# A change to a kernel

A Trainium2 kernel in raw Bass. Each change is traced through the code before it is run; then its result is given, and at the end why.

## The inputs

From the reference program:

~~~python
kernel_name = 'mk_decoder_postln_d2_seqx_r4_f53d2a'
~~~

The reference program's inputs, by name, type and shape:

~~~text
x: float32 [16, 128, 512]
ctx_2048: float32 [16, 128, 512]
pos_BxS2: int32 [16, 128]
itok_BxS_4096_4607: int32 [16, 128]
mask_BxS2_bk0: bool [16, 128]
L0_attn_A_log: float32 [512, 16]
L0_attn_x_proj_w: float32 [32, 512]
L0_attn_x_proj_b: float32 [32]
L0_attn_dt_proj_w: float32 [512, 512]
L0_attn_dt_proj_b: float32 [512]
L0_attn_out_proj_w: float32 [512, 512]
L0_attn_out_proj_b: float32 [512]
L0_xattn_Wq: float32 [2048, 512]
L0_xattn_Wk: float32 [512, 512]
L0_xattn_Wv: float32 [512, 512]
L0_xattn_Wo: float32 [512, 2048]
L0_xattn_q_norm_w: float32 [128]
L0_xattn_k_norm_w: float32 [128]
L0_ffn_W_g: float32 [2048, 512]
L0_ffn_W_u: float32 [2048, 512]
L0_ffn_W_d: float32 [512, 2048]
L1_attn_Wq: float32 [512, 512]
L1_attn_Wk: float32 [128, 512]
L1_attn_Wv: float32 [128, 512]
L1_attn_Wo: float32 [512, 512]
L1_xattn_norm_w: float32 [512]
L1_xattn_wq: float32 [512, 512]
L1_xattn_wk: float32 [512, 512]
L1_xattn_wv: float32 [512, 512]
L1_xattn_wo: float32 [512, 512]
L1_xattn_wg: float32 [512, 512]
L1_ffn_gate_w: float32 [64, 512]
L1_ffn_mask_up_w: float32 [8, 512, 8]
L1_ffn_gate_proj_w: float32 [8, 352, 512]
L1_ffn_up_proj_w: float32 [8, 352, 512]
L1_ffn_down_proj_w: float32 [8, 512, 352]
L1_ffn_inv_map: int32 [8, 8]
~~~

## The kernel

This version passes the check below. Parts that the changes do not touch are left out, as marked.

~~~python
import concourse.bass as bass
from concourse import mybir
from contextlib import ExitStack
F32 = mybir.dt.float32
BF16 = mybir.dt.bfloat16
I32 = mybir.dt.int32
U8 = mybir.dt.uint8
ALU = mybir.AluOpType
ACT = mybir.ActivationFunctionType
AX = mybir.AxisListType
P = 128
SEQS = 16
# ... lines 13 to 45 left out
class WeightLoader:
# ... lines 47 to 53 left out
    def add(self, dram, high, low, func=ACT.Copy):
        n = dram.shape[1]
        for a in range(0, n, self.WIDTH):
            b = min(n, a + self.WIDTH)
            self.chunks.append((dram[:, a:b], high[:, a:b], None if low is None else low[:, a:b], func))
    def sync(self, sp, low_done, first=0, last=None):
        for c, (src, _, low, _) in list(enumerate(self.chunks))[first:last]:
# ... lines 61 to 64 left out
    def scalar(self, act, first=0, last=None):
# ... lines 66 to 68 left out
    def vector(self, eng, low_done, first=0, last=None):
        if first:
            eng.wait_ge(low_done, first)
        for c, (src, high, low, _) in list(enumerate(self.chunks))[first:last]:
            eng.wait_ge(self.high_done, c + 1)
            if low is None:
                eng.sem_inc(low_done, 1)
            else:
                eng.tensor_tensor(low, self.stage[c % self.N][:, 0:src.shape[1]], high,
# ... lines 78 to 91 left out
class LayerNorm:
# ... lines 93 to 121 left out
    def vector_end(self, dve, s):
        dve.wait_ge(self.power.sem, self.power.at(s))
        dve.tensor_scalar(self.fr.X[:, s, :], self.r[:, :], self.mv[:, 0:1], self.rstd[:, 0:1],
                          ALU.subtract, ALU.mult).then_inc(self.steps.sem, 1)
        dve.wait_ge(self.steps.sem, self.steps.at(s, 5))
# ... lines 127 to 130 left out
class QuarterNorm:
# ... lines 132 to 160 left out
    def vector_end(self, dve, q):
        dve.wait_ge(self.power.sem, self.power.at(q))
        for s in range(self.QS):
            X = self.fr.X[:, self.QS * q + s, :]
            dve.tensor_scalar(X, X, self.mv[:, s, 0:1], self.rstd[:, s:s + 1], ALU.subtract, ALU.mult).then_inc(self.normed.sem, 1)
# ... lines 166 to 189 left out
def stage_ffn(fr, w_g, w_u, w_d):
    nc = fr.nc
    H = w_g.shape[1] // KB
    CH = 4
    CW = H // CH
    with ExitStack() as st:
# ... lines 196 to 204 left out
        ln = LayerNorm(fr, st, "f")
# ... lines 206 to 234 left out
        low = Count(fr, "f_low", CH)
# ... lines 236 to 257 left out
        def _(dve):
# ... lines 259 to 287 left out
            def low_part(s, c):
                j = c % 2
                dve.wait_ge(high.sem, high.at(s, c + 1))
                dve.tensor_tensor(pTl[j][:, :], ps_t[j][:, :], pTh[j][:, :], ALU.subtract).then_inc(low.sem, 1)
            def end(s):
                dve.wait_ge(down.sem, down.at(s))
                ln.vector(dve, s, ps_o[:, :], out_read.sem)
            def turn(s, p, first=False, last=False, last_x=False):
                for c in range(CH):
                    product(s, c, p)
                    if not first or c >= 1:
                        low_part(*((s, c - 1) if c else (s - 1, CH - 1)))
                    if c == 0 and not last_x:
                        pre_statistics(s + 2)
                    if c == 1 and not first:
                        end(s - 1)
                    if c == 2 and not first:
                        ln.vector_end(dve, s - 1)
# ... lines 306 to 314 left out
            low_part(SEQS - 1, CH - 1)
            end(SEQS - 1)
            ln.vector_end(dve, SEQS - 1)
# ... lines 318 to 353 left out
        def _(pe):
# ... lines 355 to 376 left out
            def project(s, c, first):
                j = c % 2
                pe.wait_ge(low.sem, low.at(s, c + 1))
# ... lines 380 to 402 left out
def stage_moe(fr, w_router, w_groups, inv_map, expert_id, part_mask, out):
# ... lines 404 to 413 left out
    with ExitStack() as st:
        ln = QuarterNorm(fr, st, "m")
# ... lines 416 to 593 left out
        def _(dve):
# ... lines 595 to 699 left out
            def groups(g, j, first=False, last=False):
                for q in range(TQ):
                    for b in range(IB):
# ... lines 703 to 714 left out
                        if b == 0 and q >= 2 and last:
                            ln.vector_end(dve, q - 2)
# ... lines 717 to 728 left out
            ln.vector_end(dve, TQ - 2)
# ... lines 730 to 733 left out
            ln.vector_end(dve, TQ - 1)
        @block.tensor
        def _(pe):
# ... lines 737 to 768 left out
            def up(g, q, b, j, first):
# ... lines 770 to 775 left out
                for h, (ps, kind) in enumerate(((ps_g, "gate"), (ps_u, "up"))):
# ... lines 777 to 779 left out
                    for k in range(KB):
                        high, low = part(wh[j], kind)[:, k, cols], part(wlo[j], kind)[:, k, cols]
                        pe.matmul(out, high, xTh[:, k, tok], start=False, stop=False)
                        pe.matmul(out, high, xTl[:, k, tok], start=False, stop=False)
                        mm = pe.matmul(out, low, xTh[:, k, tok], start=False, stop=(k == KB - 1))
                mm.then_inc(up_done.sem, 1)
            def down_tile(g, q, t, j, first):
# ... lines 787 to 791 left out
                for b in range(IB):
                    high, low = aTh[q % 2][:, b, t * P:(t + 1) * P], aTl[q % 2][:, b, t * P:(t + 1) * P]
                    pe.matmul(ps_d[t % 2][:, :], high, part(wh[j], "down")[:, b, :], start=(b == 0), stop=False)
                    pe.matmul(ps_d[t % 2][:, :], high, part(wlo[j], "down")[:, b, :], start=False, stop=False)
                    mm = pe.matmul(ps_d[t % 2][:, :], low, part(wh[j], "down")[:, b, :], start=False, stop=(b == IB - 1))
# ... lines 797 to 924 left out
def stage_xattn(fr, positions, freqs, norms, ctxT, wq, wk, wv, wo, tables):
# ... lines 926 to 929 left out
    with ExitStack() as st:
# ... lines 931 to 940 left out
        ln = LayerNorm(fr, st, "a")
# ... lines 942 to 955 left out
        qTh, qTl = (fr.sb(f"a_qT{n}", [P, 16, P], BF16, st) for n in "hl")
# ... lines 957 to 1089 left out
        def _(act):
# ... lines 1091 to 1098 left out
            def turned_high(n, g, j):
                if g == 0:
                    return
                for c in (2 * g - 2, 2 * g - 1):
# ... lines 1103 to 1107 left out
                    else:
                        act.activation(qTh[:, 4 * (c - QC):4 * (c - QC) + 4, :].rearrange("p h t -> p (h t)"), src,
# ... lines 1110 to 1163 left out
        def _(dve):
# ... lines 1165 to 1168 left out
            def turned_low(n, g, j):
                if g == 0:
                    return
                for c in (2 * g - 2, 2 * g - 1):
                    dve.wait_ge(t_high.sem, t_high.at(n, c + 1))
                    src = ps_t[c % 2][:, :]
                    if c < QC:
                        cols = slice(c * P, (c + 1) * P)
                        dve.tensor_tensor(kTl[j][:, :, cols], src.rearrange("p (h t) -> p h t", h=4),
                                          kTh[j][:, :, cols], ALU.subtract).then_inc(t_low.sem, 1)
                    else:
                        h = slice(4 * (c - QC), 4 * (c - QC) + 4)
                        dve.tensor_tensor(qTl[:, h, :].rearrange("p h t -> p (h t)"), src,
                                          qTh[:, h, :].rearrange("p h t -> p (h t)"), ALU.subtract).then_inc(t_low.sem, 1)
# ... lines 1183 to 1211 left out
            def maxima(s, g, p):
                dve.wait_ge(scored.sem, scored.at(s, g + 1))
                if g or late(s, 1):
                    dve.wait_ge(shifted.sem, shifted.at(s, g) if g else shifted.at(s - 1))
                dve.tensor_reduce(top[:, :], ps_s[:, :, :].rearrange("p b (h t) -> p (b h) t", h=2), AX.X, ALU.max).then_inc(topped.sem, 1)
                dve.wait_ge(topped.sem, topped.at(s, g + 1))
                dve.wait_ge(power.sem, power.at(s, QC + g + 1))
                dve.scalar_tensor_tensor(shift[:, :], top[:, :], -1.0, qscale[p][:, 4 * g:4 * g + 4],
                                         ALU.mult, ALU.mult).then_inc(shifted.sem, 1)
# ... lines 1221 to 1237 left out
            def end(s):
                dve.wait_ge(out_done.sem, out_done.at(s))
                ln.vector(dve, s, ps_o[:, :], out_read.sem)
            def turn(s, p, first=False, last=False, last_x=False):
                for g in range(4):
                    maxima(s, g, p)
# ... lines 1244 to 1248 left out
                    if not last:
                        turned_low(s + 1, g, 1 - p)
                        chunks(s + 1, g, 1 - p)
                    if g == 2 and not first:
                        ln.vector_end(dve, s - 1)
# ... lines 1254 to 1256 left out
                    if g == 1 and not first:
                        end(s - 1)
            for j in range(2):
                x_low_part(j, j)
            for g in range(4):
                turned_low(0, g, 0)
# ... lines 1263 to 1266 left out
            end(SEQS - 1)
            ln.vector_end(dve, SEQS - 1)
        @block.tensor
        def _(pe):
# ... lines 1271 to 1311 left out
            def scores(s, g, p):
# ... lines 1313 to 1315 left out
                for h in range(GH):
                    q = 4 * g + h
                    mm = three(ps_s[:, h // 2, (h % 2) * 256:(h % 2 + 1) * 256], (qTh[:, q, :], qTl[:, q, :]),
# ... lines 1319 to 1379 left out
def following(s, g, p):
    return (s, g + 1, p) if g < 3 else (s + 1, 0, 1 - p)
def pipeline(turn, eng):
    turn(0, 0, first=True)
# ... lines 1384 to 1389 left out
class HeadCore:
    GH, HW = 4, 32
    def __init__(self, fr, st, tag, key_groups, scale):
        self.fr, self.KG, self.SCALE = fr, key_groups, scale
        sb, ps = fr.sb, fr.ps
        self.qTh = [sb(f"{tag}_qTh{j}", [P, 4, P], BF16, st) for j in range(2)]
        self.qTl = [sb(f"{tag}_qTl{j}", [P, 4, P], BF16, st) for j in range(2)]
# ... lines 1397 to 1412 left out
        self.q_ready = Count(fr, f"{tag}_qready")
# ... lines 1414 to 1421 left out
        self.low = Count(fr, f"{tag}_low", 4)
# ... lines 1423 to 1428 left out
    def scores(self, pe, s, g, p, bias):
        if g == 0:
            pe.wait_ge(self.k_ready.sem, self.k_ready.at(s))
            pe.wait_ge(self.q_ready.sem, self.q_ready.at(s))
# ... lines 1433 to 1437 left out
        mm = three(pe, out, (self.qTh[p][:, g, :], self.qTl[p][:, g, :]),
# ... lines 1439 to 1441 left out
    def turn_probs(self, pe, s, g):
        pe.wait_ge(self.exps.sem, self.exps.at(s, g + 1))
        if g >= 2 or late(s, 1):
            pe.wait_ge(self.low.sem, self.low.at(s, g - 1) if g >= 2 else self.low.at(s - 1, g + 3))
# ... lines 1446 to 1448 left out
    def values(self, pe, s, g, p):
        pe.wait_ge(self.low.sem, self.low.at(s, g + 1))
# ... lines 1451 to 1477 left out
    def maxima(self, dve, s, g):
        dve.wait_ge(self.scored.sem, self.scored.at(s, g + 1))
        if g or late(s, 1):
            dve.wait_ge(self.shifted.sem, self.shifted.at(s, g) if g else self.shifted.at(s - 1))
        dve.tensor_reduce(self.top[:, :], self.ps_s[g % 2][:, :].rearrange("p (h t) -> p h t", h=4), AX.X,
                          ALU.max).then_inc(self.topped.sem, 1)
        dve.wait_ge(self.topped.sem, self.topped.at(s, g + 1))
        if g >= 2 or late(s, 1):
            dve.wait_ge(self.exps.sem, self.exps.at(s, g - 1) if g >= 2 else self.exps.at(s - 1, g + 3))
        dve.tensor_scalar(self.shift[g % 2][:, :], self.top[:, :], -self.SCALE, None, ALU.mult).then_inc(self.shifted.sem, 1)
    def low_part(self, dve, s, g):
        dve.wait_ge(self.high.sem, self.high.at(s, g + 1))
        dve.tensor_tensor(self.pTl[g % 2][:, :, :].rearrange("p h t -> p (h t)"), self.ps_t[g % 2][:, :],
                          self.pTh[g % 2][:, :, :].rearrange("p h t -> p (h t)"), ALU.subtract).then_inc(self.low.sem, 1)
# ... lines 1492 to 1500 left out
def stage_bitattn(fr, w_q, w_k, w_v, w_o, rope, causal):
    nc = fr.nc
    NQ, NK = 512, 128
    with ExitStack() as st:
        ln = LayerNorm(fr, st, "b")
        core = HeadCore(fr, st, "b", 1, HeadCore.HW ** -0.5)
# ... lines 1507 to 1532 left out
        ps_x = fr.ps("b_psx", [P, 512], F32, st)
# ... lines 1534 to 1548 left out
        q_high = Count(fr, "b_qhigh")
# ... lines 1550 to 1579 left out
        def _(act):
# ... lines 1581 to 1583 left out
            def copy_x(n, j):
                act.wait_ge(x_turned.sem, x_turned.at(n))
                act.activation(xT[j][:, :, :].rearrange("p k t -> p (k t)"), ps_x[:, 0:256].bitcast(BF16), ACT.Copy).then_inc(xT_ready.sem, 1)
# ... lines 1587 to 1589 left out
            def turned_high(n, j):
                act.wait_ge(q_turned.sem, q_turned.at(n))
                act.activation(core.qTh[j][:, :, :].rearrange("p g t -> p (g t)"), ps_x[:, :], ACT.Copy).then_inc(q_high.sem, 1)
# ... lines 1593 to 1598 left out
            def turn(s, p, first=False, last=False, last_x=False):
                for g in range(4):
                    core.high_part(act, s, g)
                    if g < 3 or not last:
                        core.exponentials(act, *following(s, g, p))
# ... lines 1604 to 1608 left out
                    if g == 1 and not first:
                        act.wait_ge(o_turned.sem, o_turned.at(s - 1))
                        act.activation(oT[:, :, :].rearrange("p k t -> p (k t)"), ps_x[:, 0:256].bitcast(BF16), ACT.Copy).then_inc(oT_ready.sem, 1)
# ... lines 1612 to 1620 left out
                copy_x(n, n)
            values(0, 0)
            turned_high(0, 0)
            core.exponentials(act, 0, 0, 0)
            pipeline(turn, act)
            qo.scalar(act, SEQS - 1)
            act.wait_ge(o_turned.sem, o_turned.at(SEQS - 1))
            act.activation(oT[:, :, :].rearrange("p k t -> p (k t)"), ps_x[:, 0:256].bitcast(BF16), ACT.Copy).then_inc(oT_ready.sem, 1)
        @block.vector
        def _(dve):
            n = [0]
            def step(ins):
                ins.then_inc(prep, 1)
                n[0] += 1
            dve.wait_ge(loaded, 96)
            step(dve.memset(ones[:, :], 1.0))
            for k, (a, size) in enumerate(zip(starts, sizes)):
                step(dve.tensor_reduce(wsum[:, k:k + 1], W[:, a:a + size], AX.X, ALU.add, apply_absolute_value=True))
            step(dve.tensor_copy(mask[:, :], maskf[:, :]))
            dve.wait_ge(wtotal, 1)
            for k, size in enumerate(sizes):
                ins = dve.tensor_scalar(sw[:, k:k + 1], ps_q[:, k:k + 1], 1.0 / (size * P), 1e-5, ALU.mult, ALU.add)
            step(ins)
            dve.wait_ge(prep, n[0])
            step(dve.reciprocal(rsw[:, :], sw[:, :]))
            step(dve.memset(invo[:, :], 0.0))
            assert n[0] == 9, n
            dve.wait_ge(prep, n[0])
            for k, (a, size) in enumerate(zip(starts, sizes)):
                step(dve.tensor_scalar(W[:, a:a + size], W[:, a:a + size], rsw[:, k:k + 1], 1.0, ALU.mult, ALU.min))
                dve.wait_ge(prep, n[0])
                step(dve.tensor_scalar(W[:, a:a + size], W[:, a:a + size], -1.0, ROUND, ALU.max, ALU.add))
            def quantize_x(k, j):
                if late(k, 1):
                    dve.wait_ge(qx.steps.sem, qx.steps.at(k - 1))
                if late(k, 2):
                    dve.wait_ge(scaled.sem, scaled.at(k - 2))
                qx.vector(dve, k, fr.X[:, k, :], inv[:, j:j + 1])
            def rotate(k, j):
                dve.wait_ge(qx.steps.sem, qx.steps.at(k, 2))
                if late(k, 2):
                    dve.wait_ge(core.v_ready.sem, core.v_ready.at(k - 2))
                dve.tensor_scalar(sc[j][:, :], sw[:, :], inv[:, j:j + 1], None, ALU.mult).then_inc(scaled.sem, 1)
                dve.wait_ge(scaled.sem, scaled.at(k))
                for src, m, r, heads, col, part, done, turned in (
                        (ps_q, qm, qr, 16, 0, 1, q_mul, q_turned), (ps_k, km, kr, 4, 1, 2, k_mul, k_turned)):
                    width = 32 * heads
                    dve.wait_ge(proj.sem, proj.at(k, part))
                    if late(k, 1):
                        dve.wait_ge(turned.sem, turned.at(k - 1))
                    dve.scalar_tensor_tensor(m[:, :], src[:, 0:width], sc[j][:, col:col + 1], table[:, 0, 0:width], ALU.mult, ALU.mult)
                    sv, rv, tv = (v.rearrange("p (h d) -> p h d", h=heads) for v in
                                  (src[:, 0:width], r[:, :], table[:, 1, 0:width]))
                    dve.scalar_tensor_tensor(rv[:, :, 0:16], sv[:, :, 16:32], sc[j][:, col:col + 1], tv[:, :, 0:16], ALU.mult, ALU.mult)
                    dve.scalar_tensor_tensor(rv[:, :, 16:32], sv[:, :, 0:16], sc[j][:, col:col + 1], tv[:, :, 16:32],
                                             ALU.mult, ALU.mult).then_inc(done.sem, 1)
            def values(k, j):
                dve.wait_ge(v_high.sem, v_high.at(k))
                dve.scalar_tensor_tensor(core.vl[j][:, :], ps_k[:, NK:2 * NK], sc[j][:, 2:3], core.vh[j][:, :],
                                         ALU.mult, ALU.subtract).then_inc(core.v_ready.sem, 1)
            def turned_low(k, j):
                dve.wait_ge(q_high.sem, q_high.at(k))
                dve.tensor_tensor(core.qTl[j][:, :, :].rearrange("p g t -> p (g t)"), ps_x[:, :],
                                  core.qTh[j][:, :, :].rearrange("p g t -> p (g t)"), ALU.subtract).then_inc(core.q_ready.sem, 1)
                dve.wait_ge(k_high.sem, k_high.at(k))
                for g in range(4):
                    rows = slice(32 * g, 32 * g + 32)
                    a = dve.tensor_tensor(core.kdl[j][rows, 0, g, :], ps_k[rows, 0:P], core.kdh[j][rows, 0, g, :], ALU.subtract)
                a.then_inc(core.k_ready.sem, 1)
            def output(s, p):
                core.divide(dve, s, p)
                dve.wait_ge(core.o_ready.sem, core.o_ready.at(s))
                if late(s, 1):
                    dve.wait_ge(qo.steps.sem, qo.steps.at(s - 1))
                    dve.wait_ge(oscaled.sem, oscaled.at(s - 1))
                qo.vector(dve, s, core.o[:, :], invo[:, :])
            def end(s):
                if late(s, 1):
                    dve.wait_ge(ln.steps.sem, ln.steps.at(s - 1))
                dve.tensor_scalar(osc[:, :], invo[:, :], sw[:, 3:4], None, ALU.mult).then_inc(oscaled.sem, 1)
# ... lines 1701 to 1724 stand in the diff
            values(0, 0)
            turned_low(0, 0)
            core.maxima(dve, 0, 0)
# ... lines 1728 to 1733 stand in the diff
                pe.wait_ge(qx.steps.sem, qx.steps.at(n))
                if late(n, 2):
                    pe.wait_ge(core.q_ready.sem, core.q_ready.at(n - 1))
                elif n == 1:
                    pe.wait_ge(xT_ready.sem, xT_ready.at(0))
                out = ps_x[:, 0:256].bitcast(BF16)
                for k in range(KB):
                    mm = pe.transpose(out[:, k * P:(k + 1) * P], qx.q[:, k * P:(k + 1) * P], fr.identb[:, :])
                mm.then_inc(x_turned.sem, 1)
            def project(n, j):
                pe.wait_ge(xT_ready.sem, xT_ready.at(n))
                if late(n, 3):
                    pe.wait_ge(out_read.sem, out_read.at(n - 3))
                elif late(n, 1):
                    pe.wait_ge(q_mul.sem, q_mul.at(n - 1))
                for k in range(KB):
                    mm = pe.matmul(ps_q[:, :], xT[j][:, k, :], wq[:, k, :], start=(k == 0), stop=(k == KB - 1))
                mm.then_inc(proj.sem, 1)
                if late(n, 1):
                    pe.wait_ge(core.k_ready.sem, core.k_ready.at(n - 1))
                for c, w in enumerate((wk, wv)):
                    for k in range(KB):
                        mm = pe.matmul(ps_k[:, c * NK:(c + 1) * NK], xT[j][:, k, :], w[:, k, :], start=(k == 0), stop=(k == KB - 1))
                mm.then_inc(proj.sem, 1)
            def turn_rows(n):
                pe.wait_ge(q_rot.sem, q_rot.at(n))
                if late(n, 2):
                    pe.wait_ge(oT_ready.sem, oT_ready.at(n - 2))
                else:
                    pe.wait_ge(xT_ready.sem, 2)
                for k in range(4):
                    mm = pe.transpose(ps_x[:, k * P:(k + 1) * P], qr[:, k * P:(k + 1) * P], fr.ident[:, :])
                mm.then_inc(q_turned.sem, 1)
                pe.wait_ge(k_rot.sem, k_rot.at(n))
                pe.wait_ge(core.v_ready.sem, core.v_ready.at(n))
                pe.transpose(ps_k[:, 0:P], kr[:, :], fr.ident[:, :]).then_inc(k_turned.sem, 1)
            def turn_output(s):
                pe.wait_ge(qo.steps.sem, qo.steps.at(s))
                pe.wait_ge(xT_ready.sem, min(s + 3, SEQS) if isinstance(s, int) else xT_ready.at(s + 2))
                out = ps_x[:, 0:256].bitcast(BF16)
                for k in range(KB):
                    mm = pe.transpose(out[:, k * P:(k + 1) * P], qo.q[:, k * P:(k + 1) * P], fr.identb[:, :])
                mm.then_inc(o_turned.sem, 1)
            def branch(s):
                pe.wait_ge(oT_ready.sem, oT_ready.at(s))
                pe.wait_ge(q_mul.sem, min(s + 3, SEQS) if isinstance(s, int) else q_mul.at(s + 2))
                for k in range(KB):
                    mm = pe.matmul(ps_q[:, :], oT[:, k, :], wo[:, k, :], start=(k == 0), stop=(k == KB - 1))
                mm.then_inc(out_done.sem, 1)
            def causal_mask(out, j):
                pe.matmul(out, fr.identb[:, :], mask[:, :], start=True, stop=False)
            def turn(s, p, first=False, last=False, last_x=False):
                for g in range(4):
                    if g < 3 or not last:
                        core.scores(pe, *following(s, g, p), causal_mask)
                    core.turn_probs(pe, s, g)
                    if g:
                        core.values(pe, s, g - 1, p)
                    elif not first:
                        core.values(pe, s - 1, 3, 1 - p)
                    if g == 0 and not last:
                        project(s + 1, 1 - p)
                    if g == 1 and not first:
                        turn_output(s - 1)
                    if g == 2 and not last:
                        turn_rows(s + 1)
                    if g == 2 and not first:
                        branch(s - 1)
                    if g == 3 and not last_x:
                        turn_x(s + 2)
            pe.wait_ge(prep, 6)
            pe.matmul(ps_q[:, 0:4], ones[:, :], wsum[:, :], start=True, stop=True).then_inc(wtotal, 1)
            pe.wait_ge(wdone, 4)
            turn_x(0)
            turn_x(1)
            project(0, 0)
            turn_rows(0)
            core.scores(pe, 0, 0, 0, causal_mask)
            pipeline(turn, pe)
            core.values(pe, SEQS - 1, 3, 1)
            turn_output(SEQS - 1)
            branch(SEQS - 1)
def stage_memory(fr, ctxT, w_q, w_k, w_v, w_o, w_g, norm, mask_row, mask_col):
    nc = fr.nc
    EPS = 1e-6
    with ExitStack() as st:
        ln = LayerNorm(fr, st, "c")
        core = HeadCore(fr, st, "c", 4, 1.0)
# ... lines 1822 to 1845 left out
        nTh = [fr.sb(f"c_nTh{j}", [P, KB * P], BF16, st) for j in range(2)]
        nTl = [fr.sb(f"c_nTl{j}", [P, KB * P], BF16, st) for j in range(2)]
# ... lines 1848 to 1854 left out
        ps_x = fr.ps("c_psx", [P, 512], F32, st)
# ... lines 1856 to 1866 left out
        n_high = Count(fr, "c_nhigh")
        n_low = Count(fr, "c_nlow")
# ... lines 1869 to 1876 left out
        q_high = Count(fr, "c_qhigh")
# ... lines 1878 to 1930 left out
        def _(act):
# ... lines 1932 to 1961 left out
                act.wait_ge(proj.sem, proj.at(n, 4))
                if late(n, 2):
                    act.wait_ge(out_gated.sem, out_gated.at(n - 2))
                act.activation(gate[j][:, :], ps_p[1][:, :], ACT.Tanh, scale=0.5).then_inc(g_tanh.sem, 1)
            def keys_high(n, j):
                act.wait_ge(k_turned.sem, k_turned.at(n))
                act.wait_ge(core.diag.sem, 4)
                for h in range(4):
                    rows = slice(32 * h, 32 * h + 32)
                    a = act.activation(core.kdh[j][rows, :, h, :], ps_x[rows, :].rearrange("p (c t) -> p c t", c=4), ACT.Copy)
                a.then_inc(k_high.sem, 1)
            def turn(s, p, first=False, last=False, last_x=False):
                for g in range(4):
                    core.high_part(act, s, g)
                    if g < 3 or not last:
                        core.exponentials(act, *following(s, g, p))
                    if g == 0:
                        if not last:
                            keys(s + 1, 1 - p)
                        if not last_x:
                            squares(s + 2)
                            context_high(s + 2, p)
                        if not first:
                            high(oTh[:, :], ps_x[:, :], o_turned, s - 1, o_high)
                    if g == 1 and not last:
                        keys_high(s + 1, 1 - p)
                        queries(s + 1, 1 - p)
                    if g == 2 and not last:
                        high(core.qTh[1 - p][:, :, :].rearrange("p g t -> p (g t)"), ps_x[:, :], q_turned, s + 1, q_high)
                        gates(s + 1, 1 - p)
                    if g == 3 and not last_x:
                        high(nTh[p][:, :], ps_x[:, :], n_turned, s + 2, n_high)
            for n in range(2):
                context_high(n, n)
                squares(n)
            for n in range(2):
                high(nTh[n][:, :], ps_x[:, :], n_turned, n, n_high)
            keys(0, 0)
            queries(0, 0)
            gates(0, 0)
            keys_high(0, 0)
            high(core.qTh[0][:, :, :].rearrange("p g t -> p (g t)"), ps_x[:, :], q_turned, 0, q_high)
            core.exponentials(act, 0, 0, 0)
            pipeline(turn, act)
            high(oTh[:, :], ps_x[:, :], o_turned, SEQS - 1, o_high)
        @block.vector
        def _(dve):
            dve.wait_ge(loaded, 48)
            dve.tensor_copy(mcol[:, :], mcol_i[:, :].bitcast(U8)).then_inc(masks, 1)
            dve.tensor_scalar(mrow[:, :, :].rearrange("p s t -> p (s t)"), mrow_i[:, :].bitcast(U8), 1e30, -1e30, ALU.mult, ALU.add).then_inc(masks, 4)
            wl.vector(dve, wlow)
            def norm_mean(n):
                dve.wait_ge(squared.sem, squared.at(n))
                if late(n, 1):
                    dve.wait_ge(power.sem, power.at(n - 1))
                dve.tensor_scalar(sse[:, :], ssq[:, :], 1.0 / D, EPS, ALU.mult, ALU.add).then_inc(mean_e.sem, 1)
            def norm_apply(n):
                dve.wait_ge(power.sem, power.at(n))
                if late(n, 1):
                    dve.wait_ge(n_turned.sem, n_turned.at(n - 1))
                dve.scalar_tensor_tensor(xn[:, :], fr.X[:, n, :], rstd[:, 0:1], normw[:, :], ALU.mult, ALU.mult).then_inc(xn_ready.sem, 1)
            def low(dst, src, high, before, at, done):
                dve.wait_ge(before.sem, before.at(at))
                dve.tensor_tensor(dst, src, high, ALU.subtract).then_inc(done.sem, 1)
            def values(n, j):
                dve.wait_ge(v_high.sem, v_high.at(n))
                dve.scalar_tensor_tensor(core.vl[j][:, :], ps_p[1][:, :], mv[j][:, 0:1], core.vh[j][:, :],
                                         ALU.mult, ALU.subtract).then_inc(core.v_ready.sem, 1)
            def keys_low(n, j):
                dve.wait_ge(k_high.sem, k_high.at(n))
                for h in range(4):
                    rows = slice(32 * h, 32 * h + 32)
                    a = dve.tensor_tensor(core.kdl[j][rows, :, h, :], ps_x[rows, :].rearrange("p (c t) -> p c t", c=4),
                                          core.kdh[j][rows, :, h, :], ALU.subtract)
                a.then_inc(core.k_ready.sem, 1)
            def end(s, p):
                dve.wait_ge(out_done.sem, out_done.at(s))
                if late(s, 1):
                    dve.wait_ge(out_free.sem, out_free.at(s - 1))
                dve.wait_ge(g_tanh.sem, g_tanh.at(s))
                dve.scalar_tensor_tensor(gated[:, :], gate[p][:, :], 1.0, ps_p[0][:, :], ALU.add, ALU.mult).then_inc(out_gated.sem, 1)
                dve.wait_ge(out_gated.sem, out_gated.at(s))
                ln.vector(dve, s, gated[:, :], out_free.sem, 0.5)
                ln.vector_end(dve, s)
            def turn(s, p, first=False, last=False, last_x=False):
                for g in range(4):
                    if g < 3 or not last:
                        core.maxima(dve, *following(s, g, p)[:2])
                    if g == 0:
                        if not first:
                            core.divide(dve, s - 1, 1 - p)
                        if not last:
                            values(s + 1, 1 - p)
                        if not last_x:
                            norm_mean(s + 2)
                        if not first:
                            low(oTl[:, :], ps_x[:, :], oTh[:, :], o_high, s - 1, o_low)
                    if g == 1:
                        core.low_part(dve, s, g)
                    if g == 1 and not first:
                        end(s - 1, 1 - p)
                    if g == 1 and not last:
                        keys_low(s + 1, 1 - p)
                    if g == 2 and not last:
                        low(core.qTl[1 - p][:, :, :].rearrange("p g t -> p (g t)"), ps_x[:, :],
                            core.qTh[1 - p][:, :, :].rearrange("p g t -> p (g t)"), q_high, s + 1, core.q_ready)
                    if g == 2 and not last_x:
                        norm_apply(s + 2)
                    if g == 3 and not last_x:
                        low(nTl[p][:, :], ps_x[:, :], nTh[p][:, :], n_high, s + 2, n_low)
                    if g != 1:
                        core.low_part(dve, s, g)
            for n in range(2):
                norm_mean(n)
                norm_apply(n)
            for n in range(2):
                low(nTl[n][:, :], ps_x[:, :], nTh[n][:, :], n_high, n, n_low)
            values(0, 0)
            keys_low(0, 0)
            low(core.qTl[0][:, :, :].rearrange("p g t -> p (g t)"), ps_x[:, :],
                core.qTh[0][:, :, :].rearrange("p g t -> p (g t)"), q_high, 0, core.q_ready)
            core.maxima(dve, 0, 0)
            pipeline(turn, dve)
            core.divide(dve, SEQS - 1, 1)
            low(oTl[:, :], ps_x[:, :], oTh[:, :], o_high, SEQS - 1, o_low)
            end(SEQS - 1, 1)
        @block.tensor
        def _(pe):
            def product(out, a, w, done):
                for k in range(KB):
                    cols = slice(k * P, (k + 1) * P)
                    mm = three(pe, out, (a[0][:, cols], a[1][:, cols]), (w[0][:, k, :], w[1][:, k, :]), k == 0, k == KB - 1)
                mm.then_inc(done.sem, 1)
            def turn_rows(rows, done):
                for k in range(KB):
                    mm = pe.transpose(ps_x[:, k * P:(k + 1) * P], rows[:, k * P:(k + 1) * P], fr.ident[:, :])
                mm.then_inc(done.sem, 1)
            def keys(n, j):
                pe.wait_ge(c_low.sem, c_low.at(n))
                if late(n, 1):
                    pe.wait_ge(g_tanh.sem, g_tanh.at(n - 1))
                product(ps_p[0][:, :], (cTh[j], cTl[j]), weights["k"], proj)
            def values(n, j):
                product(ps_p[1][:, :], (cTh[j], cTl[j]), weights["v"], proj)
            def queries(n, j):
                pe.wait_ge(n_low.sem, n_low.at(n))
                if late(n, 2):
                    pe.wait_ge(out_gated.sem, out_gated.at(n - 2))
                pe.wait_ge(k_row.sem, k_row.at(n))
                product(ps_p[0][:, :], (nTh[j], nTl[j]), weights["q"], proj)
            def gates(n, j):
                pe.wait_ge(core.v_ready.sem, core.v_ready.at(n))
                product(ps_p[1][:, :], (nTh[j], nTl[j]), weights["g"], proj)
            def turn_keys(n):
                pe.wait_ge(k_row.sem, k_row.at(n))
                if late(n, 2):
                    pe.wait_ge(o_low.sem, o_low.at(n - 2))
                else:
                    pe.wait_ge(n_low.sem, n_low.at(1))
                turn_rows(krow, k_turned)
            def turn_queries(n):
                pe.wait_ge(q_row.sem, q_row.at(n))
                pe.wait_ge(core.k_ready.sem, core.k_ready.at(n))
                turn_rows(qrow, q_turned)
            def turn_norm(n):
                pe.wait_ge(xn_ready.sem, xn_ready.at(n))
                if late(n, 2):
                    pe.wait_ge(core.q_ready.sem, core.q_ready.at(n - 1))
                elif n == 1:
                    pe.wait_ge(n_low.sem, n_low.at(0))
                turn_rows(xn, n_turned)
            def turn_output(s):
                pe.wait_ge(core.o_ready.sem, core.o_ready.at(s))
                pe.wait_ge(n_low.sem, min(s + 3, SEQS) if isinstance(s, int) else n_low.at(s + 2))
                turn_rows(core.o, o_turned)
            def branch(s):
                pe.wait_ge(o_low.sem, o_low.at(s))
                pe.wait_ge(k_row.sem, min(s + 3, SEQS) if isinstance(s, int) else k_row.at(s + 2))
                pe.wait_ge(q_row.sem, min(s + 2, SEQS) if isinstance(s, int) else q_row.at(s + 1))
                product(ps_p[0][:, :], (oTh, oTl), weights["o"], out_done)
            def mask(out, j):
                pe.matmul(out, one[:, :], mcur[j][:, :, :].rearrange("p h t -> p (h t)"), start=True, stop=False)
            def turn(s, p, first=False, last=False, last_x=False):
                for g in range(4):
                    if g < 3 or not last:
                        core.scores(pe, *following(s, g, p), mask)
                    core.turn_probs(pe, s, g)
                    if g == 0 and not last:
                        keys(s + 1, 1 - p)
                    if g == 1 and not last:
                        turn_keys(s + 1)
                    if g == 1 and not first:
                        branch(s - 1)
                    if g == 2 and not last:
                        turn_queries(s + 1)
                    if g == 3 and not last_x:
                        turn_norm(s + 2)
                    if g:
                        core.values(pe, s, g - 1, p)
                    elif not first:
                        core.values(pe, s - 1, 3, 1 - p)
                    if g == 0 and not last:
                        values(s + 1, 1 - p)
                    if g == 0 and not first:
                        turn_output(s - 1)
                    if g == 1 and not last:
                        queries(s + 1, 1 - p)
                    if g == 2 and not last:
                        gates(s + 1, 1 - p)
# ... lines 2171 to 2187 left out
def stage_ssm(fr, x_in, xT, w_dt, b_dt, w_x, b_x, w_out, b_out, a_log, bc_dram):
# ... lines 2189 to 2193 left out
    with ExitStack() as st:
# ... lines 2195 to 2219 left out
        ln = QuarterNorm(fr, st, "s")
# ... lines 2221 to 2397 left out
        def _(dve):
# ... lines 2399 to 2424 left out
            for q in range(TQ):
# ... lines 2426 to 2437 left out
                if q >= 2:
                    ln.vector_end(dve, q - 2)
# ... lines 2440 to 2452 left out
            ln.vector_end(dve, TQ - 2)
            add_branch(TQ - 1, range(QS))
            norm(TQ - 1)
            ln.vector_end(dve, TQ - 1)
# ... lines 2457 to 2616 left out
~~~

## The check

Each version is built for the chip and then run in the instruction-level simulator with its race detector on. The run must end, and the outputs must be finite and agree with the reference within bounds. A version can fail by a data race, a semaphore race, a deadlock, NaN or inf, wrong values, a read of memory that it has not written, or a refusal by the build. The simulator fills memory that was never written with NaN and refuses most reads of bytes that still belong to an earlier tile. The race detector takes semaphore waits and drains, with what follows from them, as order. Queue order serves between TensorE's matmuls and transposes, except in the row-tile case below; on another engine it does not order a compute instruction's write after an earlier compute instruction's read, whatever the distance. It also counts as data races, when nothing orders them, two engines on one PSUM bank and 32-partition quadrant, reads included; two matmuls from different row tiles of one tiling mode into one bank and quadrant; and two Pool instructions in which different Q7 cores both read or both write the same 16 partitions, the cores being counted from each operand's start partition. A wait on an engine's compute instruction covers its earlier compute instructions. Most reads of SBUF or PSUM bytes last written under another tensor's name are refused, padding included.

## Change 1, to the kernel above

~~~diff
--- before.py
+++ after.py
@@ -1701,24 +1701,37 @@
                 dve.wait_ge(oscaled.sem, oscaled.at(s))
                 dve.wait_ge(out_done.sem, out_done.at(s))
                 ln.vector(dve, s, ps_q[:, :], out_read.sem, osc[:, 0:1])
-                ln.vector_end(dve, s)
             def turn(s, p, first=False, last=False, last_x=False):
                 for g in range(4):
-                    if g < 3 or not last:
-                        core.maxima(dve, *following(s, g, p)[:2])
                     if g == 0:
+                        if g < 3 or not last:
+                            core.maxima(dve, *following(s, g, p)[:2])
                         if not first:
                             output(s - 1, 1 - p)
                         if not last:
                             rotate(s + 1, 1 - p)
                             values(s + 1, 1 - p)
-                    if g == 1 and not last_x:
-                        quantize_x(s + 2, p)
-                    if g == 2 and not last:
-                        turned_low(s + 1, 1 - p)
-                    if g == 3 and not first:
-                        end(s - 1)
-                    core.low_part(dve, s, g)
+                        core.low_part(dve, s, g)
+                    if g == 1:
+                        if g < 3 or not last:
+                            core.maxima(dve, *following(s, g, p)[:2])
+                        if not last_x:
+                            quantize_x(s + 2, p)
+                        core.low_part(dve, s, g)
+                    if g == 2:
+                        if not last:
+                            turned_low(s + 1, 1 - p)
+                        if g < 3 or not last:
+                            core.maxima(dve, *following(s, g, p)[:2])
+                        if not first:
+                            end(s - 1)
+                        core.low_part(dve, s, g)
+                    if g == 3:
+                        if g < 3 or not last:
+                            core.maxima(dve, *following(s, g, p)[:2])
+                        if not first:
+                            ln.vector_end(dve, s - 1)
+                        core.low_part(dve, s, g)
             for k in range(2):
                 quantize_x(k, k)
             rotate(0, 0)
@@ -1728,6 +1741,7 @@
             pipeline(turn, dve)
             output(SEQS - 1, 1)
             end(SEQS - 1)
+            ln.vector_end(dve, SEQS - 1)
         @block.tensor
         def _(pe):
             def turn_x(n):
~~~

### Trace

1. The hunks, in order, all in `stage_bitattn` on the Vector queue.
   - Hunk 1a: `end(s)` loses its last line `ln.vector_end(dve, s)`. It touches `fr.X[:, s, :]`, `r`, `mv`, `rstd`, `power` and `steps`.
   - Hunk 1b: `turn` is written out per `g`. For g=0 and g=1 it has `maxima`, the side work, then `low_part`, as before.
   - Hunk 1c: for g=2, `turned_low(s + 1, 1 - p)` now precedes `core.maxima(dve, *following(s, g, p)[:2])`. It touches `ps_x`, `ps_k`, `core.qTl`, `core.kdl`, `q_ready` and `k_ready`, against `top`, `shift[1]` and `shifted`.
   - Hunk 1d: `end(s - 1)` moves from g=3 to g=2, ahead of `low_part(s, 2)`.
   - Hunk 1e: `ln.vector_end(dve, s - 1)` stands in g=3, between `maxima` and `low_part(s, 3)`.
   - Hunk 2: `ln.vector_end(dve, SEQS - 1)` follows the final `end`.

2. Hunks 1a, 1e and 2: is each sequence finished exactly once? With `first` at s=0, no end is run. Turn s=1 runs `end(0)` at g=2 and `vector_end(0)` at g=3. The last turn, s=15, runs `end(14)` and `vector_end(14)`, and the tail runs `end(15)` and `vector_end(15)`. That makes 16 of each.

3. Does delaying `vector_end` let `r` or `mv` be overwritten early? The next `ln.vector` is in the next turn's g=2, behind `vector_end` of the previous sequence. That one ends in `dve.wait_ge(self.steps.sem, self.steps.at(s, 5))`, and `end` waits `ln.steps.at(s - 1)` as well. Closed. No Vector instruction between the two halves uses this LayerNorm's buffers.

4. Does g=0 or g=1 change? The conditions `g < 3 or not last` are true there, and the order is as before. `output` comes after `maxima` in g=0, and `quantize_x` comes after `maxima` in g=1. Closed.

5. Hunk 1d: can `end(s - 1)` at g=2 wait for something that comes only after `low_part(s, 2)`? It waits `out_done.at(s - 1)`, incremented by PE `branch(s - 1)` in PE's g=2. Before that PE runs `scores(s, 3)`, `turn_probs(s, 2)`, `values(s, 1)` and `turn_rows(s + 1)`. `turn_probs(s, 2)` waits `low.at(s, 1)`, which `low_part(s, 0)` gives. `values(s, 1)` waits `low.at(s, 2)`, which `low_part(s, 1)` in g=1 gives. `branch` waits `q_mul` for s+2 rotations, and `rotate(s + 1)` in g=0 supplies them. The result of `low_part(s, 2)` is first needed by `values(s, 2)` in PE's g=3. This move alone closes no printed cycle.

6. Hunk 1d again, for the reuse of `ps_q`: for s up to 13, PE's next write after `branch(s - 1)` is `project(s + 2)`, in turn s+1, and it waits `out_read.at(s - 1)`. Reading earlier cannot race with it. `oscaled` is still raised once per end, and `output(s)` waits for it in the next turn. Closed.

7. Hunk 1c: what must happen before `turned_low(s + 1)` can pass its first wait? It begins with `dve.wait_ge(q_high.sem, q_high.at(k))`. The increment is ACT's `turned_high`: `act.activation(core.qTh[j]..., ps_x[:, :], ACT.Copy).then_inc(q_high.sem, 1)`, behind `q_turned.at(n)`. PE raises `q_turned` for s+1 in `turn_rows(s + 1)`, in its g=2.

8. Where does ACT run `turned_high(s + 1)`? The call in `turn` is in lines left out, so its place is bounded from the printed ones.
   - For s>=1, `turn_rows(s + 1)` waits `oT_ready.at(s - 1)`, raised by ACT's g=1 line after `o_turned`. A call in ACT's g=0, or in g=1 ahead of that copy, would therefore block the passing kernel.
   - The call is thus after that copy, in g=1 or later. The PE producer is in g=2, and the sister `stage_memory` places its `q_turned` copy under `if g == 2 and not last`, so g=2 is the natural place.
   - It cannot be put later than g=2 without holding up `scores(s + 1, 0)`, which waits `q_ready` in PE's g=3. ACT's g=3 is headed by `exponentials(s + 1, 0)`, which depends on that.

9. What precedes it in ACT's g=2? The head of each ACT trip is `core.high_part(act, s, g)` and then `core.exponentials(act, *following(s, g, p))`, which at g=2 is `exponentials(s, 3)`. Its body is left out. `maxima` guards the rewrite of `shift[g % 2]` with `exps`, so the exponentials read `shift`, and the value for (s, 3) exists only after `maxima(s, 3)` raises `shifted` to `at(s, 4)`.

10. The first trip, by hand, s=0, g=2. Vector has done `maxima(0, 2)` and `low_part(0, 1)` in g=1. It then stands in `turned_low(1)` at `q_high.at(1)`, which needs the second `q_high` increment, since `turned_high(0, 0)` in the prologue gave only one. PE can finish `scores(0, 3)`, `turn_probs(0, 2)`, `values(0, 1)` and `turn_rows(1)`, so `q_turned` rises. ACT does `high_part(0, 2)` and reaches `exponentials(0, 3)`, which needs `shifted.at(0, 4)`. Only `maxima(0, 3)` on Vector raises that, and it now stands behind `turned_low(1)`. ACT reaches `turned_high(1)` only after the exponentials. The cycle is Vector on `q_high`, ACT on `shifted`, Vector again.

11. Could another engine break it? Both increments belong to one queue each, and the Trainium skill states the ScalarE and VectorE queues are strict FIFO, so neither can pass its blocked instruction. In the earlier order `maxima(0, 3)` stood ahead of `turned_low(1)`, so ACT could go on to the copy. PE's progress does not help. The one escape is a `turned_high` call placed in ACT's g=1 after the oT copy, which the printed lines do not exclude but which runs against the pattern of step 8.

12. Would a race appear sooner? `turned_low` and `maxima` touch different tensors, and every wait of each travels with it. Nothing in the swap removes an order.

13. Forecast: the split of `end` is sound in count and order. The swap in g=2 makes Vector wait for a copy that ACT issues behind exponentials needing the maxima still queued on Vector, already in the first turn. A hang is expected on every schedule, with a small doubt for the unprinted place of `turned_high`.

Verdict before the run: it deadlocks (chance of passing: 10 in 100).

### Result

The version deadlocked.

~~~text
DeadlockException: Deadlock detected!
simulate(): machine quiescent with 12 timeline(s) still parked — deadlock:
  Core 0: DVE waits for ACT, ACT waits for DVE.
  The program has branches, so an instruction said to be still to come may never run.
  Core 0: DVE is stuck at I-9622 (TensorTensor, kernel.py:1683): b_qhigh (Sem216) is 1 and must be >= 2. ACT I-9168 (Activation, kernel.py:1592) would add 1, but comes 5 instructions after I-9162, where ACT is stuck; 4 more instructions would add to it.
  Core 0: ACT is stuck at I-9162 (EventSemaphore, just before kernel.py:1468): b_shifted (Sem191) is 3 and must be >= 4. DVE I-9633 (TensorScalarPtr, kernel.py:1487) would add 1, but comes 8 instructions after I-9622, where DVE is stuck; 20 more instructions would add to it.
  Core 0: PE is stuck at I-10415 (EventSemaphore, just before kernel.py:1
~~~

## Trying a fix

Step 10 found this cycle. DVE stands at line 1683 in `turned_low(1)`, `b_qhigh` 1 of 2; ACT stands before line 1468, `b_shifted` 3 of 4, five instructions short of its copy at line 1592. `maxima(0, 3)`, line 1487, must precede `turned_low(1)`. The PE line is cut.

~~~diff
--- before.py
+++ after.py
@@ -1720,8 +1720,8 @@
                         core.low_part(dve, s, g)
                     if g == 2:
+                        if g < 3 or not last:
+                            core.maxima(dve, *following(s, g, p)[:2])
                         if not last:
                             turned_low(s + 1, 1 - p)
-                        if g < 3 or not last:
-                            core.maxima(dve, *following(s, g, p)[:2])
                         if not first:
                             end(s - 1)
~~~

With `maxima` first in g=2, `shifted` reaches 4, ACT passes its exponentials and raises `q_high` before Vector needs it; every later turn repeats that order. The earlier `end(s - 1)` waits for `branch(s - 1)`, whose waits need only `low_part(s, 1)` and earlier Vector work. The delayed `vector_end` still precedes the next `ln.vector`. The remaining risk is a left-out wait on `ln.steps`, `ln.power` or `X` that counted on the halves standing together. Chance of passing: 88 in 100.

The patched version passed the check.

The run confirms that `maxima` ahead of `turned_low` removes the deadlock with the rest of the change in place; the patched version was not run on a chip. The patch cures the fault and gives up only the swap of hunk 1c. The split of `end` and its move to g=2, ahead of `low_part(s, 2)`, stay and passed together; neither was run alone. No other printed place has the slip.

## Why change 1 failed

The deciding rule comes from the code and the message: an increment that stands behind a blocked instruction of its own queue cannot arrive. The Trainium skill adds that the ScalarE and VectorE queues are strict FIFO, so neither increment can overtake. Before the change, `maxima` stood first in every trip and released ACT's exponentials before Vector waited for the copy. A chip with the same queues and semaphores would hang too (not run).

The trace in hindsight. The forecast of a hang was right, and steps 7 and 10 decided it.

Steps 8 and 9 rested on left-out lines: the place of `turned_high` in ACT's turn and the body of `exponentials`. The message settles what mattered: the copy comes 5 instructions after the wait on b_shifted, so the escape of step 11, a call in g=1, is not taken.

The patched version keeps `end(s - 1)` in g=2 ahead of `low_part(s, 2)` and passed, which bears out the order of step 5. It also keeps the split of steps 2 and 3 and the earlier read of `ps_q` of step 6, and no fault showed there.

To carry over. When a wait on another engine is moved ahead of work on the same queue, list what that other engine must finish before its increment, and check that none of it needs the work just overtaken.
